# A change to a kernel

A Trainium2 kernel in raw Bass. Each change is traced through the code before it is run; then its result is given, and at the end why.

## The inputs

From the reference program:

~~~python
kernel_name = 'mk_recurrent_d1_jaxref_r8_22ec8c'
~~~

The reference program's inputs, by name, type and shape:

~~~text
L0_attn_x: float32 [4, 1024, 128]
L0_attn_Wqkv: float32 [384, 128]
L0_attn_Wout: float32 [128, 128]
L0_ffn_wqkv: float32 [2, 128, 1536]
L0_ffn_q_scale: float32 [2, 64]
L0_ffn_k_scale: float32 [2, 64]
L0_ffn_wo: float32 [2, 512, 128]
L0_ffn_ln_g: float32 [2, 128]
L0_ffn_ln_b: float32 [2, 128]
L0_ffn_w1: float32 [2, 128, 682]
L0_ffn_b1: float32 [2, 682]
L0_ffn_w2: float32 [2, 341, 128]
L0_ffn_b2: float32 [2, 128]
~~~

## The kernel

This version passes the check below. Parts that the changes do not touch are left out, as marked.

~~~python
from contextlib import ExitStack
import numpy as np
import concourse.bass as bass
from concourse import mybir
from concourse.alu_op_type import AluOpType as ALU
ACT = mybir.ActivationFunctionType
AX_X = mybir.AxisListType.X
F32 = mybir.dt.float32
F32R = mybir.dt.float32r
BF16 = mybir.dt.bfloat16
I32 = mybir.dt.int32
P = 128
BATCH, SEQ, DIM = 4, 1024, 128
TOKENS = BATCH * SEQ
TILES = TOKENS // P
TPB = SEQ // P
CHUNK = 512
CHUNKS = TOKENS // CHUNK
CPB = SEQ // CHUNK
ROW = SEQ + 1
DEPTH = 2
HEADS, HD, WIN = 8, 64, 64
INNER = HEADS * HD
HID = int(DIM * 4 * 2 / 3)
PARTS = [(c, min(P, HID - c)) for c in range(0, HID, P)]
NPART = len(PARTS)
AH, AHD, ABLK = 16, 8, 32
GROUPS, INGRP = 4, 4
BLKS = P // ABLK
VW = AHD + 1
NEG = -1e30
EPS = 1e-5
MAGIC = float(0x5F3759DF)
def live(n, k, count):
    return not isinstance(n, int) or 0 <= n + k < count
def wait(eng, sem, value):
    if not isinstance(value, int) or value > 0:
        eng.wait_ge(sem, value)
def steps(eng, first, start, stop, last, step):
    for n in range(first, start):
        step(n, n % 2)
    with eng.Fori(0, (stop - start) // 2) as it:
        for u in range(2):
            step(it * 2 + (start + u), (start + u) % 2)
    for n in range(stop, last + 1):
        step(n, n % 2)
def pairs(eng, count, body):
    body(0)
    with eng.Fori(1, count) as it:
        body(it)
def build(nc, a, out):
    with ExitStack() as ctx:
        def sb(name, shape, dt=F32):
            return ctx.enter_context(nc.sbuf_tensor(name, shape, dt))
        def sem(name):
            return ctx.enter_context(nc.semaphore(name))
        X = sb("X", [P, TOKENS])
        XS = [sb(f"XS{i}", [P, BATCH * ROW]) for i in range(2)]
        D = sb("D", [P, TOKENS])
        A_OUT = sb("A_OUT", [P, TOKENS])
# ... lines 61 to 72 left out
        raw = sb("raw", [P, 3 * INNER])
        wqkv = sb("wqkv", [P, 2, 3 * INNER], F32R)
# ... lines 75 to 78 left out
        raw1 = sb("raw1", [P, 2 * HID])
        w1 = sb("w1", [P, 2, 2 * HID], F32R)
        w2 = sb("w2", [P, NPART, DIM])
        vecs = sb("vecs", [P, 3])
        b1 = sb("b1", [P, 2 * NPART])
        bias1 = sb("bias1", [P, 2 * NPART])
# ... lines 85 to 98 left out
        V = sb("V", [P, 2, INNER])
        VB = sb("VB", [P, 2, INNER])
# ... lines 101 to 122 left out
        ps = ctx.enter_context(nc.psum_tensor("ps", [P, 8, CHUNK], F32))
# ... lines 124 to 127 left out
        ffn_in = sem("ffn_in")
# ... lines 129 to 136 left out
        wqkv_hi = sem("wqkv_hi")
        wqkv_made = sem("wqkv_made")
        w1_hi = sem("w1_hi")
        w1_made = sem("w1_made")
        bias_mm = sem("bias_mm")
# ... lines 142 to 145 left out
        ln_rstd = sem("ln_rstd")
# ... lines 147 to 149 left out
        xs_dma = sem("xs_dma")
# ... lines 151 to 153 left out
        ffn_a = sem("ffn_a")
# ... lines 155 to 157 left out
        x_new = sem("x_new")
# ... lines 159 to 187 left out
        l_kn = sem("l_kn")
# ... lines 189 to 192 left out
        l_tr = sem("l_tr")
# ... lines 194 to 206 left out
        l_y = sem("l_y")
# ... lines 208 to 212 left out
        block = ctx.enter_context(nc.Block())
        def x_before_local(L):
            return CHUNKS + L * (TILES + CHUNKS)
        def x_before_ffn(L):
            return x_before_local(L) + TILES
        N_CONST = 9
        N_FFN = 3 + NPART
        NEWTON = 12
        def rstd_before(L, j):
            return NEWTON * (1 + L * CHUNKS + j)
        def xs_before_local(L):
            return 32 * (CHUNKS + L * (TILES + CHUNKS))
        def xs_before_ffn(L):
            return xs_before_local(L) + 32 * TILES
        SPLITS_BEFORE_L = [L * TILES for L in range(DEPTH)]
        def shifted(xs, j, width):
            per = SEQ // width
            return xs[:, bass.ds((j // per) * ROW + (j % per) * width, width)]
        def part(t, j, width):
            return t[:, bass.ds(j * width, width)]
        def hd(ap):
            return ap.rearrange("p (h d) -> p h d", h=HEADS)
        @block.sync
        def _(sp):
# ... lines 237 to 243 left out
            def load_attn(L):
                sp.dma_start(raw[:], a["wqkv"][L]).then_inc(attn_in, 16)
                sp.dma_start(scales[:], a["scales"][L]).then_inc(attn_in, 16)
            def load_wo(L):
                sp.dma_start(wo[:], a["wo"][L].rearrange("(c p) n -> p c n", p=P)).then_inc(wo_in, 16)
            def load_ffn(L):
                sp.dma_start(raw1[:], a["w1"][L]).then_inc(ffn_in, 16)
                for c, (u, n) in enumerate(PARTS):
                    sp.dma_start(w2[0:n, c, :], a["w2"][L, u:u + n, :]).then_inc(ffn_in, 16)
                sp.dma_start(vecs[:], a["vecs"][L]).then_inc(ffn_in, 16)
                sp.dma_start(b1[:], a["b1"][L]).then_inc(ffn_in, 16)
            def held(value):
                return value if isinstance(value, int) else sp.snap(value)
            def copy_shifted(xs, j, width, done):
                per = SEQ // width
                col, src, done = held((j // per) * ROW + (j % per) * width), held(j * width), held(done)
                late = held(col + 1)
                sp.wait_ge(x_new, done)
                sp.dma_start(xs[0:64, bass.ds(col, width)], X[0:64, bass.ds(src, width)]).then_inc(xs_dma, 16)
                sp.dma_start(xs[64:P, bass.ds(late, width)], X[64:P, bass.ds(src, width)]).then_inc(xs_dma, 16)
            load_wo(0)
            load_ffn(0)
            sp.wait_ge(awt_made, 1)
            load_attn(0)
            with sp.Fori(0, CHUNKS) as j:
                copy_shifted(XS[0], j, CHUNK, j + 1)
            for L in range(DEPTH):
                if L + 1 < DEPTH:
                    sp.wait_ge(wqkv_made, 1 + L)
                    load_attn(L + 1)
                def back(n, par):
                    nxt = 1 - par
                    base = L * TILES
                    turned, done = held(2 * (base + n + 1)), held(base + n + 1)
                    scored, pv1 = held(2 * (base + n)), held(base + n)
                    if live(n, 0, TILES):
                        sp.wait_ge(l_tre, turned)
                        wait(sp, l_score, scored)
                        sp.dma_start(kT[:, nxt, :, 0:WIN], kT[:, par, :, P:P + WIN]).then_inc(k_prev[nxt], 16)
                        sp.wait_ge(l_ve, done)
                        sp.dma_start(VB[64:P, par, :], V[0:64, par, :]).then_inc(v_prev[par], 16)
                        wait(sp, l_o, pv1)
                        sp.dma_start(VB[0:64, nxt, :], V[64:P, par, :]).then_inc(v_prev[nxt], 16)
                    if live(n, -2, TILES):
                        copy_shifted(XS[1], n - 2, P, x_before_local(L) + n - 1)
                if L == 0:
                    sp.wait_ge(zeros_made, 2)
                    sp.wait_ge(windows_zero, 1)
                    sp.dma_start(kT[:, 0, :, 0:WIN], kT[:, 1, :, P:P + WIN]).then_inc(k_prev[0], 16)
                    sp.dma_start(VB[0:64, 0, :], V[64:P, 1, :]).then_inc(v_prev[0], 16)
                steps(sp, 0, 2, TILES, TILES + 1, back)
                sp.wait_ge(x_new, x_before_ffn(L))
                if L + 1 < DEPTH:
                    load_wo(L + 1)
                    with sp.Fori(0, CHUNKS) as j:
                        copy_shifted(XS[0], j, CHUNK, x_before_ffn(L) + 1 + j)
                    load_ffn(L + 1)
            for half in range(2):
                sp.dma_start(part(x_in, half, TOKENS // 2), part(a["xT"], half, TOKENS // 2)).then_inc(gate_x, 16)
            with sp.Fori(0, CHUNKS) as j:
                col, made = held(j * CHUNK), held(j + 1)
                sp.wait_ge(gate_out, made)
                sp.dma_start(out[:, bass.ds(col, CHUNK)], x_in[:, bass.ds(col, CHUNK)]).then_inc(stored, 16)
            sp.wait_ge(k_prev[0], 16 * (TILES * DEPTH // 2 + 1))
            sp.wait_ge(v_prev[0], 32 * TILES * DEPTH // 2 + 16)
            sp.wait_ge(stored, 16 * CHUNKS)
        @block.tensor
        def _(pe):
            def mm(o, l, r, start=True, stop=True):
                return nc.tensor.matmul(o, l, r, start=start, stop=stop, skip_group_check=True)
            def mm3(o, l_hi, l_lo, r_hi, r_lo):
                mm(o, l_hi, r_hi, True, False)
                mm(o, l_hi, r_lo, False, False)
                return mm(o, l_lo, r_hi, False, True)
            def turn(o, i):
                return nc.tensor.matmul(o, i, ident[:], is_transpose=True, start=True, stop=True,
                                        skip_group_check=True)
            def norm_stats(r, src):
                base = r * CHUNKS
                def step(j, par):
                    if live(j, 0, CHUNKS):
                        wait(pe, ln_centred, (base + j - 1) if not isinstance(j, int) or j > 1 else 0)
                        mm(ps[:, par, :], mean_w[:], src(j)).then_inc(ln_mean, 1)
                    if live(j, -1, CHUNKS):
                        pe.wait_ge(ln_squared, base + j)
                        for k in range(4):
                            last = mm(ps[:, 2, bass.ds((j - 1) * 4 + k, 1)], sq[:, 1 - par, k * P:(k + 1) * P], mean_c[:])
                        last.then_inc(ln_var, 1)
                steps(pe, 0, 2, CHUNKS, CHUNKS, step)
            def norm_bcast(n, par, base, bank):
                pe.wait_ge(ln_diag, base + n + 1)
                mm(ps[:, bank, :], ones[:], diag[:, par, :]).then_inc(ln_bcast, 1)
            pe.wait_ge(const_made, 1)
            pe.wait_ge(lnx_in, 16 * CHUNKS)
            norm_stats(0, lambda j: part(D, j, CHUNK))
            def a_project(j, par):
# ... lines 340 to 345 left out
                if live(j, 2, CHUNKS):
                    wait(pe, x_new, j + 1)
                    norm_bcast(j + 2, par, 0, 4 + par)
            pe.wait_ge(const_in, 16 * N_CONST)
# ... lines 350 to 395 left out
            for L in range(DEPTH):
# ... lines 397 to 401 left out
                def project(c, hi, lo, made):
                    mm3(ps[:, c, :], hi, lo, wqkv[:, 0, c * INNER:(c + 1) * INNER],
                        wqkv[:, 1, c * INNER:(c + 1) * INNER]).then_inc(made, 1)
                def transposed(n, par, src, ready):
                    pe.wait_ge(ready, base + n + 1)
                    for c in range(4):
                        last = turn(ps[:, 3, c * P:(c + 1) * P], src[:, par, c * P:(c + 1) * P])
                    last.then_inc(l_tr, 1)
                def local(n, par):
# ... lines 411 to 442 left out
                    if live(n, 2, TILES):
                        wait(pe, l_kn, base + n + 2)
                        project(1, *now, l_qk)
                    if live(n, 0, TILES):
# ... lines 447 to 454 left out
                    if live(n, -2, TILES):
                        if not live(n, 0, TILES):
                            pe.wait_ge(x_new, x_before_local(L) + n - 2)
                        pe.wait_ge(l_oe, base + n - 1)
                        if live(n, 0, TILES):
# ... lines 460 to 473 left out
                                    vv = (V if w else VB)[:, nxt, h * HD:(h + 1) * HD]
                                    last = mm(ps[64 * grp:64 * grp + 64, 7, s * P + 64 * w:s * P + 64 * w + 64],
                                              vv, pT[:, grp, s * P + 64 * w:s * P + 64 * w + 64])
                        last.then_inc(l_o, 1)
                def live_mask(n):
                    if isinstance(n, int):
                        return min(n % TPB, 1)
                    k = n % TPB
                    return ((k + TPB - 1) // TPB)
                steps(pe, -2, 2, TILES - 2, TILES + 1, local)
                pe.wait_ge(ffn_in, 16 * N_FFN * (L + 1))
                for c in range(2 * NPART):
                    u, n = PARTS[c % NPART]
                    u += (c // NPART) * HID
                    last = mm(ps[0:n, 7, c:c + 1], raw1[:, u:u + n], vecs[:, 1:2])
                last.then_inc(bias_mm, 1)
                pe.wait_ge(xs_dma, xs_before_ffn(L))
                pe.wait_ge(w1_made, 1 + L)
                fb, nb = L * CHUNKS, (1 + L) * CHUNKS
                def ffn(j, par):
                    def up(c):
                        if live(j, 0, CHUNKS):
                            u, n = PARTS[c]
                            for side, off in ((0, HID), (1, 0)):
                                if side == 0:
                                    wait(pe, ffn_gelu, NPART * (fb + j - 1) + c + 1)
                                else:
                                    wait(pe, ffn_hid, NPART * (fb + j - 1) + c + 1)
                                w = slice(off + u, off + u + n)
                                mm3(ps[0:n, 2 + 2 * c + side, :], w1[:, 0, w], w1[:, 1, w], split[:, par, 0, :],
                                    split[:, par, 1, :]).then_inc(ffn_a if side else ffn_g, 1)
                    if live(j, 3, CHUNKS):
                        wait(pe, ln_scaled, fb + j + 2)
                        if live(j, 2, CHUNKS):
                            pe.wait_ge(ln_rstd, rstd_before(L, j + 2) + 1)
                        mm(ps[:, 0, :], mean_w[:], shifted(XS[1], j + 3, CHUNK)).then_inc(ln_mean, 1)
                    if live(j, 0, CHUNKS):
                        pe.wait_ge(ffn_lo, fb + j + 1)
                    up(0)
                    up(1)
                    if live(j, 3, CHUNKS):
                        pe.wait_ge(ln_squared, nb + j + 4)
                        for k in range(4):
                            last = mm(ps[:, 0, k:k + 1], sq[:, 1 - par, k * P:(k + 1) * P], mean_c[:])
                        last.then_inc(ln_var, 1)
                    up(2)
                    if live(j, 2, CHUNKS):
                        if live(j, 3, CHUNKS):
                            pe.wait_ge(ln_rstd, rstd_before(L, j + 3) + 1)
                        norm_bcast(j + 2, par, nb, 0)
                    if live(j, -1, CHUNKS):
                        wait(pe, x_new, (x_before_ffn(L) + j - 1) if not isinstance(j, int) or j > 1 else 0)
                        for c, (u, n) in enumerate(PARTS):
                            pe.wait_ge(ffn_hid, NPART * (fb + j - 1) + c + 1)
                            last = mm(ps[:, 1, :], w2[0:n, c, :], hid[0:n, c, :], c == 0, c == NPART - 1)
                        last.then_inc(ffn_y, 1)
                steps(pe, -3, 3, CHUNKS - 3, CHUNKS, ffn)
        @block.scalar
        def _(act):
            def norm_stats(r):
                base = r * CHUNKS
                def step(j, par):
                    act.wait_ge(ln_centred, base + j + 1)
                    wait(act, ln_var, base + j - 1)
                    nc.scalar.activation(sq[:, par, :], part(D, j, CHUNK), ACT.Square).then_inc(ln_squared, 1)
                steps(act, 0, 2, CHUNKS, CHUNKS - 1, step)
            norm_stats(0)
            def a_project(j, par):
                act.wait_ge(x_new, j + 1)
                wait(act, a_qk_mm, 4 * (j - 1))
                nc.scalar.activation(split[:, par, 0, :], part(X, j, CHUNK), ACT.Copy).then_inc(a_hi, 1)
# ... lines 545 to 570 left out
            for L in range(DEPTH):
                base = L * TILES
                def local(n, par):
                    nxt = 1 - par
                    def square(c):
                        act.wait_ge(l_qk, 2 * (base + n + 2) + c + 1)
                        wait(act, l_norm, base + n + 2)
                        nc.scalar.activation(sq[:, c, :], ps[:, c, :], ACT.Square).then_inc(l_sq, 1)
                    def turned_probs(grp):
                        act.wait_ge(l_pT, 2 * (base + n - 1) + grp + 1)
                        nc.scalar.activation(pT[:, grp, :], ps[:, 6, :], ACT.Copy).then_inc(l_pTe, 1)
                    if live(n, 2, TILES):
                        square(0)
                    if live(n, 0, TILES):
                        act.wait_ge(l_tr, 2 * (base + n) + 1)
                        nc.scalar.activation(qT[:, par, :, :], ps[:, 3, :].rearrange("p (c t) -> p c t", c=4),
                                             ACT.Copy).then_inc(l_tre, 1)
                    if live(n, 0, TILES):
                        act.wait_ge(l_v, base + n + 1)
                        wait(act, l_o, base + n - 1)
                        if live(n, -1, TILES):
                            act.wait_ge(v_prev[nxt], 32 * ((base + n - 1) // 2 + 1))
                        nc.scalar.activation(V[:, par, :], ps[:, 2, :], ACT.Copy).then_inc(l_ve, 1)
                    if live(n, -1, TILES):
                        wait(act, l_o, base + n - 1)
                        turned_probs(0)
                    if live(n, 0, TILES):
                        act.wait_ge(l_tr, 2 * (base + n) + 2)
                        nc.scalar.activation(kT[:, par, :, WIN:WIN + P], ps[:, 3, :].rearrange("p (c t) -> p c t", c=4),
                                             ACT.Copy).then_inc(l_tre, 1)
                    if live(n, 2, TILES):
                        square(1)
                    if live(n, -1, TILES):
                        turned_probs(1)
                    if live(n, -2, TILES):
                        act.wait_ge(l_o, base + n - 1)
                        wait(act, l_y, base + n - 3)
                        nc.scalar.activation(oT[:, par, :], ps[:, 7, :], ACT.Copy).then_inc(l_oe, 1)
                    if live(n, 0, TILES):
                        for grp in range(2):
                            act.wait_ge(l_max, 2 * (base + n) + grp + 1)
                            for s in range(4):
                                nc.scalar.activation(prob[:, par, grp, s * P:(s + 1) * P],
                                                     ps[:, 4 + grp, s * P:(s + 1) * P], ACT.Exp,
                                                     bias=nmax[:, par, grp * 4 + s:grp * 4 + s + 1],
                                                     accum_out=rsum[:, par, grp * 4 + s:grp * 4 + s + 1]).then_inc(l_exp, 1)
                steps(act, -2, 4, TILES - 2, TILES + 1, local)
                fb, nb = L * CHUNKS, (1 + L) * CHUNKS
                def ffn(j, par):
                    if live(j, 3, CHUNKS):
                        act.wait_ge(ln_centred, nb + j + 4)
                        act.wait_ge(ln_var, nb + j + 2)
                        nc.scalar.activation(sq[:, 1 - par, :], part(D, j + 3, CHUNK), ACT.Square).then_inc(ln_squared, 1)
                    if live(j, 0, CHUNKS):
                        for c, (u, n) in enumerate(PARTS):
                            act.wait_ge(ffn_g, NPART * (fb + j) + c + 1)
                            wait(act, ffn_hid, NPART * (fb + j - 1) + c + 1)
                            nc.scalar.activation(gel[c][0:n, :], ps[0:n, 2 + 2 * c, :], ACT.Gelu,
                                                 bias=bias1[0:n, NPART + c:NPART + c + 1]).then_inc(ffn_gelu, 1)
                    if live(j, 2, CHUNKS):
                        act.wait_ge(ln_scaled, fb + j + 3)
                        wait(act, ffn_a, NPART * (fb + j + 1))
                        nc.scalar.activation(split[:, par, 0, :], tA[:], ACT.Copy).then_inc(ffn_hi, 1)
                act.wait_ge(w1_made, 1 + L)
                steps(act, -3, 1, CHUNKS - 3, CHUNKS - 1, ffn)
            def silu(j, par):
                act.wait_ge(x_new, x_before_ffn(DEPTH - 1) + j + 1)
                nc.scalar.activation(part(X, j, CHUNK), part(X, j, CHUNK), ACT.Silu).then_inc(gate_silu, 1)
            steps(act, 0, 0, CHUNKS, CHUNKS - 1, silu)
        @block.vector
        def _(dve):
            v = nc.vector
            def rsqrt(s, t, sem, uses, s_in, low=None):
                links = [0]
                def link(ins):
                    links[0] += 1
                    ins.then_inc(sem, 1)
                    dve.wait_ge(sem, uses * NEWTON + links[0])
# ... lines 649 to 660 left out
            def newt_u(s):
                return newt[:, 1, 0:s.shape[1]]
            def split_into(slot, src, width, made, value):
                hi, lo = split[:, slot, 0, 0:width], split[:, slot, 1, 0:width]
                v.tensor_copy(hi, src).then_inc(split_hi, 1)
                dve.wait_ge(split_hi, value + 1)
                v.tensor_tensor(lo, src, hi.bitcast(F32), ALU.subtract).then_inc(made, 1)
            def norm_stats(r, src):
                base = r * CHUNKS
                def step(j, par):
                    dve.wait_ge(ln_mean, base + j + 1)
                    v.tensor_tensor(part(D, j, CHUNK), src(j), ps[:, par, :], ALU.subtract).then_inc(ln_centred, 1)
                steps(dve, 0, 0, CHUNKS, CHUNKS - 1, step)
            def norm_rstd(r):
                dve.wait_ge(ln_var, (r + 1) * CHUNKS)
                rsqrt(rstd[:], newt[:, 0, :], ln_rstd, r, ps[:, 2, 0:TILES])
            dve.wait_ge(ones_made, 1)
            v.tensor_scalar(mean_c[:], ones[:, 0:1], 1.0 / DIM, None, ALU.mult)
            v.tensor_scalar(mean_w[:], ones[:], 1.0 / DIM, None, ALU.mult).then_inc(const_made, 1)
            def clear_first(xs):
                for b in range(BATCH):
                    last = v.memset(xs[64:P, b * ROW:b * ROW + 1], 0.0)
                last.then_inc(zeros_made, 1)
# ... lines 684 to 686 left out
            dve.wait_ge(const_in, 16 * N_CONST)
            v.tensor_copy(awt[:, 0, :], raw[:, 0:4 * P]).then_inc(awt_hi, 1)
            v.tensor_copy(ident_bf[:], ident[:])
            v.tensor_copy(lmask[:], mask_in[:, 0:2 * CHUNK])
            v.tensor_copy(amask[:], mask_in[:, 2 * CHUNK:2 * CHUNK + P])
            dve.wait_ge(awt_hi, 1)
            v.tensor_tensor(awt[:, 1, :], raw[:, 0:4 * P], awt[:, 0, :].bitcast(F32), ALU.subtract).then_inc(awt_made, 1)
            norm_rstd(0)
            def a_project(j, par):
# ... lines 696 to 702 left out
                if live(j, 1, CHUNKS):
                    dve.wait_ge(ln_bcast, j + 2)
                    v.tensor_tensor(part(X, j + 1, CHUNK), part(D, j + 1, CHUNK), ps[:, 4 + nxt, :],
                                    ALU.mult).then_inc(x_new, 1)
                rotated(0, tA)
                rotated(1, tB)
                if live(j, 1, CHUNKS):
                    dve.wait_ge(a_hi, j + 2)
                    dve.wait_ge(x_new, j + 2)
                    v.tensor_tensor(split[:, nxt, 1, :], part(X, j + 1, CHUNK), split[:, nxt, 0, :].bitcast(F32),
                                    ALU.subtract).then_inc(a_split, 1)
# ... lines 714 to 716 left out
            def a_tile(n, par):
                nxt = 1 - par
                if live(n, 1, TILES):
                    dve.wait_ge(a_score, n + 2)
                    sc = ps[:, 0:4, 0:P].rearrange("p g (h k) -> p g h k", h=INGRP)
                    v.tensor_reduce(amax[:, nxt, :], sc, AX_X, ALU.max).then_inc(a_max, 1)
                    dve.wait_ge(a_max, n + 2)
                    wait(dve, a_pT, n)
# ... lines 725 to 735 left out
                    o = ps[:, 6, 0:AH * VW].rearrange("p (h c) -> p h c", h=AH)
                    v.reciprocal(rinvA[:, par, :], o[:, :, AHD]).then_inc(a_rinv, 1)
                    dve.wait_ge(a_rinv, n + 1)
                    wait(dve, a_oT, n - 1)
                    v.tensor_tensor(oA[:, par, :].rearrange("p (h c) -> p h c", h=AH), o[:, :, 0:AHD],
                                    rinvA[:, par, :].unsqueeze(2).broadcast_to([P, AH, AHD]), ALU.mult).then_inc(a_on, 1)
            steps(dve, -1, 3, TILES - 1, TILES - 1, a_tile)
            dve.wait_ge(a_done, TILES)
            clear_first(XS[1])
            def attn_weights(L):
                dve.wait_ge(attn_in, 32 * (L + 1))
                v.tensor_copy(wqkv[:, 0, :], raw[:]).then_inc(wqkv_hi, 1)
                for i in range(2):
                    sc = scales[:, i, :].unsqueeze(1).broadcast_to([P, TPB, HD])
                    tab, rot = [t.rearrange("p i (n d) -> p i n d", d=HD) for t in (ltab, lrot)]
                    v.tensor_tensor(rot[:, 2 * i], tab[:, 2 * i], sc, ALU.mult)
                    for half in range(2):
                        d, o = slice(32 * half, 32 * half + 32), slice(32 - 32 * half, 64 - 32 * half)
                        last = v.tensor_tensor(rot[:, 2 * i + 1, :, d], tab[:, 2 * i + 1, :, d], sc[:, :, o], ALU.mult)
                dve.wait_ge(wqkv_hi, 1 + L)
                v.tensor_tensor(wqkv[:, 1, :], raw[:], wqkv[:, 0, :].bitcast(F32), ALU.subtract).then_inc(wqkv_made, 1)
            def ffn_weights(L):
                dve.wait_ge(ffn_in, 16 * N_FFN * (L + 1))
                v.tensor_scalar(w1[:, 0, :], raw1[:], vecs[:, 0:1], None, ALU.mult).then_inc(w1_hi, 1)
                dve.wait_ge(bias_mm, 1 + L)
                n_last = PARTS[-1][1]
                full = lambda t: t.rearrange("p (s c) -> p s c", s=2)[:, :, 0:NPART - 1]
                rest = lambda t: t.rearrange("p (s c) -> p s c", s=2)[0:n_last, :, NPART - 1:NPART]
                v.tensor_tensor(full(bias1[:]), full(ps[:, 7, 0:2 * NPART]), full(b1[:]), ALU.add)
                v.tensor_tensor(rest(bias1[:]), rest(ps[:, 7, 0:2 * NPART]), rest(b1[:]), ALU.add)
                dve.wait_ge(w1_hi, 1 + L)
                v.scalar_tensor_tensor(w1[:, 1, :], raw1[:], vecs[:, 0:1], w1[:, 0, :].bitcast(F32), ALU.mult,
                                       ALU.subtract).then_inc(w1_made, 1)
            attn_weights(0)
            for L in range(DEPTH):
                dve.wait_ge(wqkv_made, 1 + L)
                dve.wait_ge(xs_dma, xs_before_local(L))
                base = L * TILES
                def link(m, k, slot=0):
                    y, s, u = nt[:, 0, :], nt[:, 1, :], newt[:, 1, 0:2 * HEADS]
                    if k == 1:
                        dve.wait_ge(l_norm, base + m + 1)
                        ins = v.tensor_scalar(s, s, 1e-24, None, ALU.max)
                    else:
                        dve.wait_ge(l_newton, (base + m) * NEWTON + k - 1)
                    if k == 2:
                        ins = v.tensor_scalar(y.bitcast(I32), s.bitcast(I32), 1, None, ALU.logical_shift_right)
                    elif k == 3:
                        ins = v.tensor_scalar(y.bitcast(I32), y.bitcast(I32), -1.0, MAGIC, ALU.mult, ALU.add)
                    elif k == NEWTON:
                        ins = v.scalar_tensor_tensor(ss[:, slot, :], u, 1.5, y, ALU.add, ALU.mult)
                    elif k > 3 and k % 3 == 1:
                        ins = v.tensor_tensor(u, s, y, ALU.mult)
                    elif k > 3 and k % 3 == 2:
                        ins = v.scalar_tensor_tensor(u, u, -0.5, y, ALU.mult, ALU.mult)
                    elif k > 3:
                        ins = v.scalar_tensor_tensor(y, u, 1.5, y, ALU.add, ALU.mult)
                    ins.then_inc(l_newton, 1)
                def local(n, par):
                    nxt = 1 - par
                    def links(first, last):
                        if live(n, 2, TILES):
                            for k in range(first, last + 1):
                                link(n + 2, k)
                    def maxima(grp):
                        if live(n, 0, TILES):
                            dve.wait_ge(l_score, 2 * (base + n) + grp + 1)
                            v.tensor_reduce(nmax[:, par, 4 * grp:4 * grp + 4],
                                            ps[:, 4 + grp, :].rearrange("p (s k) -> p s k", s=4),
                                            AX_X, ALU.max, negate=True).then_inc(l_max, 1)
                    if live(n, 1, TILES):
                        wait(dve, l_km, base + n + 1)
                        dve.wait_ge(l_newton, (base + n + 2) * NEWTON)
                        v.tensor_tensor(hd(kn[:]), hd(ps[:, 1, :]),
                                        ss[:, nxt, 8:16].unsqueeze(2).broadcast_to([P, HEADS, HD]),
                                        ALU.mult).then_inc(l_kn, 1)
                        wait(dve, l_tr, 2 * (base + n) - 1)
                        dve.wait_ge(l_qm, base + n + 2)
                        v.tensor_tensor(qr[:, nxt, :], tA[:], tB[:], ALU.add).then_inc(l_qr, 1)
                    if live(n, -1, TILES):
                        dve.wait_ge(l_exp, 8 * (base + n))
                        v.reciprocal(rinv[:, nxt, 4:8], rsum[:, nxt, 4:8]).then_inc(l_rinv, 1)
                    if live(n, 2, TILES):
                        pos = ((n + 2) % TPB) * HD
                        dve.wait_ge(l_sq, 2 * (base + n + 2) + 1)
                        wait(dve, l_qr, base + n + 2)
                        v.tensor_tensor(hd(tA[:]), hd(ps[:, 0, :]), row8(0, pos, 0, HD), ALU.mult)
                        v.tensor_tensor(hd(tB[:])[:, :, 0:32], hd(ps[:, 0, :])[:, :, 32:64], row8(1, pos, 0, 32), ALU.mult)
                        v.tensor_tensor(hd(tB[:])[:, :, 32:64], hd(ps[:, 0, :])[:, :, 0:32], row8(1, pos, 32, 32),
                                        ALU.mult).then_inc(l_qm, 1)
                        v.tensor_reduce(nt[:, 1, 0:8], hd(sq[:, 0, :]), AX_X, ALU.add)
                        dve.wait_ge(l_sq, 2 * (base + n + 2) + 2)
                        v.tensor_reduce(nt[:, 1, 8:16], hd(sq[:, 1, :]), AX_X, ALU.add).then_inc(l_norm, 1)
                    links(1, 1)
                    maxima(0)
                    links(2, 2)
                    if live(n, 3, TILES):
                        wait(dve, l_v, base + n + 2)
                        split_into(nxt, shifted(XS[0], n + 3, P), P, l_split, SPLITS_BEFORE_L[L] + n + 3)
                    links(3, 4)
                    maxima(1)
                    links(5, 6)
                    if live(n, -2, TILES):
                        dve.wait_ge(l_y, base + n - 1)
                        x = part(X, n - 2, P)
                        v.tensor_tensor(x, x, ps[:, 3, 0:P], ALU.add).then_inc(x_new, 1)
                    links(7, 8)
                    links(9, 9)
                    if live(n, 0, TILES):
                        dve.wait_ge(l_exp, 8 * (base + n) + 4)
                        v.reciprocal(rinv[:, par, 0:4], rsum[:, par, 0:4]).then_inc(l_rinv, 1)
                    links(10, 11)
                    if live(n, 2, TILES):
                        wait(dve, l_qn, base + n + 1)
                        wait(dve, l_kn, base + n + 1)
                        link(n + 2, NEWTON, par)
                def row8(tab, pos, off, width):
                    return lrot[:, tab, bass.ds(pos + off, width)].unsqueeze(1).broadcast_to([P, HEADS, width])
                steps(dve, -3, 2, TILES - 4, TILES + 1, local)
                ffn_weights(L)
                if L + 1 < DEPTH:
                    attn_weights(L + 1)
                dve.wait_ge(w1_made, 1 + L)
                fb, nb = L * CHUNKS, (1 + L) * CHUNKS
                def ffn(j, par):
                    def hidden(c):
                        if live(j, -1, CHUNKS):
                            u, n = PARTS[c]
                            dve.wait_ge(ffn_gelu, NPART * (fb + j - 1) + c + 1)
                            dve.wait_ge(ffn_a, NPART * (fb + j - 1) + c + 1)
                            v.scalar_tensor_tensor(hid[0:n, c, :], ps[0:n, 3 + 2 * c, :], bias1[0:n, c:c + 1],
                                                   gel[c][0:n, :], ALU.add, ALU.mult).then_inc(ffn_hid, 1)
                    def links(first, last):
                        if live(j, 3, CHUNKS):
                            y, s, u = newt[:, 0, 0:4], newt[:, 0, 4:8], newt[:, 1, 0:4]
                            for k in range(first, last + 1):
                                if k == 1:
                                    dve.wait_ge(ln_var, nb + j + 4)
                                dve.wait_ge(ln_rstd, rstd_before(L, j + 3) + k - 1)
                                if k == 1:
                                    ins = v.tensor_scalar(s, ps[:, 0, 0:4], EPS, None, ALU.add)
                                elif k == 2:
                                    ins = v.tensor_scalar(y.bitcast(I32), s.bitcast(I32), 1, None, ALU.logical_shift_right)
                                elif k == 3:
                                    ins = v.tensor_scalar(y.bitcast(I32), y.bitcast(I32), -1.0, MAGIC, ALU.mult, ALU.add)
                                elif k % 3 == 1:
                                    ins = v.tensor_tensor(u, s, y, ALU.mult)
                                elif k % 3 == 2:
                                    ins = v.scalar_tensor_tensor(u, u, -0.5, y, ALU.mult, ALU.mult)
                                else:
                                    to = rstd[:, bass.ds((j + 3) * 4, 4)] if k == NEWTON else y
                                    ins = v.scalar_tensor_tensor(to, u, 1.5, y, ALU.add, ALU.mult)
                                ins.then_inc(ln_rstd, 1)
                    wait(dve, ffn_y, (fb + j - 1) if live(j, -1, CHUNKS) else 0)
                    hidden(0)
                    if live(j, 3, CHUNKS):
                        dve.wait_ge(ln_mean, nb + j + 4)
                        v.tensor_tensor(part(D, j + 3, CHUNK), shifted(XS[1], j + 3, CHUNK), ps[:, 0, :],
                                        ALU.subtract).then_inc(ln_centred, 1)
                    hidden(1)
                    hidden(2)
                    if live(j, -2, CHUNKS):
                        dve.wait_ge(ffn_y, fb + j - 1)
                        x = part(X, j - 2, CHUNK)
                        v.scalar_tensor_tensor(x, ps[:, 1, :], vecs[:, 2:3], x, ALU.add, ALU.add).then_inc(x_new, 1)
                    links(1, 6)
                    if live(j, 2, CHUNKS):
                        dve.wait_ge(ln_bcast, nb + j + 3)
                        wait(dve, ffn_hi, fb + j + 2)
                        wait(dve, ffn_lo, fb + j + 2)
                        v.tensor_tensor(tA[:], part(D, j + 2, CHUNK), ps[:, 0, :], ALU.mult).then_inc(ln_scaled, 1)
                    links(7, 9)
                    if live(j, 2, CHUNKS):
                        dve.wait_ge(ln_scaled, fb + j + 3)
                        dve.wait_ge(ffn_hi, fb + j + 3)
                        v.tensor_tensor(split[:, par, 1, :], tA[:], split[:, par, 0, :].bitcast(F32),
                                        ALU.subtract).then_inc(ffn_lo, 1)
                    links(10, 12)
                steps(dve, -3, 3, CHUNKS - 3, CHUNKS + 1, ffn)
            dve.wait_ge(gate_x, 32)
            def gate(j, par):
                if live(j, 0, CHUNKS):
                    dve.wait_ge(gate_silu, j + 1)
                    g = part(A_OUT, j, CHUNK)
                    v.tensor_tensor(g, g, part(X, j, CHUNK), ALU.mult).then_inc(gate_mul, 1)
                if live(j, -1, CHUNKS):
                    dve.wait_ge(gate_mul, j)
                    x = part(x_in, j - 1, CHUNK)
                    v.tensor_tensor(x, x, part(A_OUT, j - 1, CHUNK), ALU.add).then_inc(gate_out, 1)
            steps(dve, 0, 2, CHUNKS, CHUNKS, gate)
        @block.gpsimd
        def _(pool):
# ... lines 928 to 930 left out
            g.memset(kT[:, 1, :, P:P + WIN], 0.0).then_inc(windows_zero, 1)
            pool.wait_ge(const_in, 16 * N_CONST)
            for s in range(2):
                last = g.tensor_copy(vexp[:, s, :].rearrange("p (b h c) -> p b h c", h=INGRP, c=VW)[:, :, :, AHD],
                                     pmask[:].unsqueeze(1).broadcast_to([P, BLKS * GROUPS, INGRP]))
            last.then_inc(vones_made, 1)
            def norm_diag(j, slot, used):
                wait(pool, ln_bcast, used)
                g.tensor_tensor(diag[:, slot, :].rearrange("p (k t) -> p k t", k=4),
                                ident[:].unsqueeze(1).broadcast_to([P, 4, P]),
                                rstd[:, bass.ds(j * 4, 4)].unsqueeze(2).broadcast_to([P, 4, P]),
                                ALU.mult).then_inc(ln_diag, 1)
            pool.wait_ge(ln_rstd, NEWTON)
            def a_project(j, par):
                if live(j, 2, CHUNKS):
                    norm_diag(j + 2, par, j + 1)
                if live(j, 0, CHUNKS):
                    for i, (dst, s, t) in enumerate(((qA, tA, tB), (kR, kA, kB))):
                        pool.wait_ge(a_tab, 4 * j + 2 * i + 2)
                        g.tensor_tensor(part(dst, j, CHUNK), s[:], t[:], ALU.add).then_inc(a_rot, 1)
            steps(pool, -2, 0, CHUNKS - 2, CHUNKS - 1, a_project)
            pool.wait_ge(a_rot, 2 * CHUNKS)
            def a_tile(n, par):
                if live(n, 0, TILES):
                    wait(pool, a_score, n - 1)
                    g.tensor_tensor(kexp[:, par, :].rearrange("p (b h k) -> p b h k", b=BLKS, h=INGRP),
                                    part(kR, n, P).rearrange("p (b k) -> p b k", b=BLKS).unsqueeze(2)
# ... lines 958 to 961 left out
            for L in range(DEPTH):
                base = L * TILES
                def row8(tab, pos, off, width):
                    return lrot[:, tab, bass.ds(pos + off, width)].unsqueeze(1).broadcast_to([P, HEADS, width])
                def normalise(m, slot, grp):
                    pool.wait_ge(l_rinv, 2 * (base + m) + grp + 1)
                    p4 = prob[:, slot, grp, :].rearrange("p (s k) -> p s k", s=4)
                    g.tensor_tensor(p4, p4, rinv[:, slot, 4 * grp:4 * grp + 4].unsqueeze(2).broadcast_to([P, 4, P]),
                                    ALU.mult).then_inc(l_prob, 1)
                def local(n, par):
                    nxt = 1 - par
                    if live(n, -1, TILES):
                        normalise(n - 1, nxt, 1)
                    if live(n, 1, TILES):
                        pos = ((n + 1) % TPB) * HD
                        pool.wait_ge(l_qr, base + n + 2)
                        g.tensor_tensor(hd(qr[:, nxt, :]), hd(qr[:, nxt, :]),
                                        ss[:, nxt, 0:8].unsqueeze(2).broadcast_to([P, HEADS, HD]),
                                        ALU.mult).then_inc(l_qn, 1)
                        pool.wait_ge(l_kn, base + n + 2)
                        wait(pool, l_kr, base + n + 1)
                        g.tensor_tensor(hd(kA[:]), hd(kn[:]), row8(2, pos, 0, HD), ALU.mult)
                        g.tensor_tensor(hd(kB[:])[:, :, 0:32], hd(kn[:])[:, :, 32:64], row8(3, pos, 0, 32), ALU.mult)
                        g.tensor_tensor(hd(kB[:])[:, :, 32:64], hd(kn[:])[:, :, 0:32], row8(3, pos, 32, 32),
                                        ALU.mult).then_inc(l_km, 1)
                        pool.wait_ge(l_km, base + n + 2)
                        wait(pool, l_tr, 2 * (base + n))
                        g.tensor_tensor(kr[:, nxt, :], kA[:], kB[:], ALU.add).then_inc(l_kr, 1)
                    if live(n, 0, TILES):
                        normalise(n, par, 0)
                steps(pool, -1, 2, TILES - 2, TILES, local)
                def ffn_norm(j, par):
                    pool.wait_ge(ln_rstd, rstd_before(L, j + 1))
                    norm_diag(j, par, (1 + L) * CHUNKS + j - 1)
                steps(pool, 0, 0, CHUNKS, CHUNKS - 1, ffn_norm)
def shape_constants():
    f = np.float32
    c = {}
    c["ident"] = np.eye(P, dtype=f)
    i = np.arange(P) % WIN
    k = np.arange(2 * WIN)
    ok = np.where(k[None] < WIN, k[None] >= i[:, None], k[None] - WIN <= i[:, None])
    first = ok & ~((np.arange(P)[:, None] < WIN) & (k[None] < WIN))
    local = [np.tile(np.where(m, 0, NEG), (1, 4)) for m in (first, ok)]
    i, k = np.arange(P) % ABLK, np.arange(ABLK)
    c["masks"] = np.concatenate(local + [np.tile(np.where(k[None] <= i[:, None], 0, NEG), (1, INGRP))], 1).astype(f)
    p = np.arange(P)
    c["hmask"] = (p[:, None] // AHD % INGRP == np.arange(INGRP)[None]).astype(f)
    c["pmask"] = (p[:, None] // ABLK == np.arange(INGRP)[None]).astype(f)
    inv = (f(1.0) / f(10000.0) ** (np.arange(0, AHD, 2, dtype=f) / f(AHD))).astype(f)
    t = (np.arange(SEQ, dtype=f)[None] * inv[p % (AHD // 2)][:, None]).astype(f)
    sign = np.where(p % AHD < AHD // 2, -1, 1).astype(f)[:, None]
    c["arot"] = np.stack([np.cos(t), np.sin(t) * sign], 1).astype(f)
    half = np.arange(0, HD, 2, dtype=f)
    inv = (f(1.0) / f(10000.0) ** (half / f(HD))).astype(f)
    t = np.arange(SEQ, dtype=f)
    fr = (t[:, None] * inv[None]).astype(f)
    b = ((half + f(0.4 * HD)) / f(1.4 * HD)).astype(f)
    power = ((t - SEQ // 2) / f(WIN // 2)).astype(f)
    sc = (b[None] ** power[:, None]).astype(f)
    two = lambda x: np.concatenate([x, x], -1)
    cos, sin, sc = two(np.cos(fr)), np.concatenate([-np.sin(fr), np.sin(fr)], -1), two(sc)
    tabs = np.stack([cos * sc * 8, sin * sc * 8, cos / sc, sin / sc]).astype(f)
    c["ltab"] = np.ascontiguousarray(tabs.reshape(4, TPB, P, HD).transpose(2, 0, 1, 3).reshape(P, 4, TPB * HD))
    return c
def kernel(L0_attn_x, L0_attn_Wqkv, L0_attn_Wout, L0_ffn_wqkv, L0_ffn_q_scale, L0_ffn_k_scale, L0_ffn_wo,
# ... lines 1028 to 1050 left out
    ins = {n: nc.dram_tensor(f"in_{n}", x.shape, mybir.dt.from_np(x.dtype), kind="ExternalInput").ap()
           for n, x in arrays.items()}
    out = nc.dram_tensor("out_T", (DIM, TOKENS), F32, kind="ExternalOutput").ap()
# ... lines 1054 to 1057 left out
~~~

## The check

Each version is built for the chip and then run in the instruction-level simulator with its race detector on. The run must end, and the outputs must be finite and agree with the reference within bounds. A version can fail by a data race, a semaphore race, a deadlock, NaN or inf, wrong values, a read of memory that it has not written, or a refusal by the build. The simulator fills memory that was never written with NaN and refuses most reads of bytes that still belong to an earlier tile. The race detector takes semaphore waits and drains, with what follows from them, as order. Queue order serves between TensorE's matmuls and transposes, except in the row-tile case below; on another engine it does not order a compute instruction's write after an earlier compute instruction's read, whatever the distance. It also counts as data races, when nothing orders them, two engines on one PSUM bank and 32-partition quadrant, reads included; two matmuls from different row tiles of one tiling mode into one bank and quadrant; and two Pool instructions in which different Q7 cores both read or both write the same 16 partitions, the cores being counted from each operand's start partition. A wait on an engine's compute instruction covers its earlier compute instructions. Most reads of SBUF or PSUM bytes last written under another tensor's name are refused, padding included.

## Change 1, to the kernel above

~~~diff
--- before.py
+++ after.py
@@ -17,6 +17,7 @@
 CHUNK = 512
 CHUNKS = TOKENS // CHUNK
 CPB = SEQ // CHUNK
+TPC = CHUNK // P
 ROW = SEQ + 1
 DEPTH = 2
 HEADS, HD, WIN = 8, 64, 64
@@ -48,6 +49,12 @@
     body(0)
     with eng.Fori(1, count) as it:
         body(it)
+def handover(local, ffn, end=(None,) * 3):
+    for k in range(3):
+        if end[k]:
+            end[k]()
+        ffn(k - 3, (k - 3) % 2)
+        local(TILES - 1 + k, (TILES - 1 + k) % 2)
 def build(nc, a, out):
     with ExitStack() as ctx:
         def sb(name, shape, dt=F32):
@@ -254,10 +261,13 @@
                 sp.dma_start(b1[:], a["b1"][L]).then_inc(ffn_in, 16)
             def held(value):
                 return value if isinstance(value, int) else sp.snap(value)
-            def copy_shifted(xs, j, width, done):
+            def copy_shifted(xs, j, width, done, copied=None):
                 per = SEQ // width
                 col, src, done = held((j // per) * ROW + (j % per) * width), held(j * width), held(done)
                 late = held(col + 1)
+                if copied is not None:
+                    copied = held(copied)
+                    sp.wait_ge(xs_dma, copied)
                 sp.wait_ge(x_new, done)
                 sp.dma_start(xs[0:64, bass.ds(col, width)], X[0:64, bass.ds(src, width)]).then_inc(xs_dma, 16)
                 sp.dma_start(xs[64:P, bass.ds(late, width)], X[64:P, bass.ds(src, width)]).then_inc(xs_dma, 16)
@@ -285,7 +295,7 @@
                         wait(sp, l_o, pv1)
                         sp.dma_start(VB[0:64, nxt, :], V[64:P, par, :]).then_inc(v_prev[nxt], 16)
                     if live(n, -2, TILES):
-                        copy_shifted(XS[1], n - 2, P, x_before_local(L) + n - 1)
+                        copy_shifted(XS[1], n - 2, P, x_before_local(L) + n - 1, xs_before_local(L) + 32 * (n - 2))
                 if L == 0:
                     sp.wait_ge(zeros_made, 2)
                     sp.wait_ge(windows_zero, 1)
@@ -480,16 +490,16 @@
                         return min(n % TPB, 1)
                     k = n % TPB
                     return ((k + TPB - 1) // TPB)
-                steps(pe, -2, 2, TILES - 2, TILES + 1, local)
-                pe.wait_ge(ffn_in, 16 * N_FFN * (L + 1))
-                for c in range(2 * NPART):
-                    u, n = PARTS[c % NPART]
-                    u += (c // NPART) * HID
-                    last = mm(ps[0:n, 7, c:c + 1], raw1[:, u:u + n], vecs[:, 1:2])
-                last.then_inc(bias_mm, 1)
-                pe.wait_ge(xs_dma, xs_before_ffn(L))
-                pe.wait_ge(w1_made, 1 + L)
+                steps(pe, -2, 2, TILES - 2, TILES - 2, local)
                 fb, nb = L * CHUNKS, (1 + L) * CHUNKS
+                def bias():
+                    pe.wait_ge(ffn_in, 16 * N_FFN * (L + 1))
+                    pe.wait_ge(l_kn, base + TILES)
+                    for c in range(2 * NPART):
+                        u, n = PARTS[c % NPART]
+                        u += (c // NPART) * HID
+                        last = mm(ps[0:n, 1, c:c + 1], raw1[:, u:u + n], vecs[:, 1:2])
+                    last.then_inc(bias_mm, 1)
                 def ffn(j, par):
                     def up(c):
                         if live(j, 0, CHUNKS):
@@ -503,11 +513,13 @@
                                 mm3(ps[0:n, 2 + 2 * c + side, :], w1[:, 0, w], w1[:, 1, w], split[:, par, 0, :],
                                     split[:, par, 1, :]).then_inc(ffn_a if side else ffn_g, 1)
                     if live(j, 3, CHUNKS):
+                        pe.wait_ge(xs_dma, xs_before_local(L) + 32 * TPC * (j + 4))
                         wait(pe, ln_scaled, fb + j + 2)
                         if live(j, 2, CHUNKS):
                             pe.wait_ge(ln_rstd, rstd_before(L, j + 2) + 1)
                         mm(ps[:, 0, :], mean_w[:], shifted(XS[1], j + 3, CHUNK)).then_inc(ln_mean, 1)
                     if live(j, 0, CHUNKS):
+                        pe.wait_ge(w1_made, 1 + L)
                         pe.wait_ge(ffn_lo, fb + j + 1)
                     up(0)
                     up(1)
@@ -527,7 +539,8 @@
                             pe.wait_ge(ffn_hid, NPART * (fb + j - 1) + c + 1)
                             last = mm(ps[:, 1, :], w2[0:n, c, :], hid[0:n, c, :], c == 0, c == NPART - 1)
                         last.then_inc(ffn_y, 1)
-                steps(pe, -3, 3, CHUNKS - 3, CHUNKS, ffn)
+                handover(local, ffn, (bias, None, None))
+                steps(pe, 0, 3, CHUNKS - 3, CHUNKS, ffn)
         @block.scalar
         def _(act):
             def norm_stats(r):
@@ -614,7 +627,7 @@
                                                      ps[:, 4 + grp, s * P:(s + 1) * P], ACT.Exp,
                                                      bias=nmax[:, par, grp * 4 + s:grp * 4 + s + 1],
                                                      accum_out=rsum[:, par, grp * 4 + s:grp * 4 + s + 1]).then_inc(l_exp, 1)
-                steps(act, -2, 4, TILES - 2, TILES + 1, local)
+                steps(act, -2, 4, TILES - 2, TILES - 2, local)
                 fb, nb = L * CHUNKS, (1 + L) * CHUNKS
                 def ffn(j, par):
                     if live(j, 3, CHUNKS):
@@ -631,8 +644,9 @@
                         act.wait_ge(ln_scaled, fb + j + 3)
                         wait(act, ffn_a, NPART * (fb + j + 1))
                         nc.scalar.activation(split[:, par, 0, :], tA[:], ACT.Copy).then_inc(ffn_hi, 1)
+                handover(local, ffn)
                 act.wait_ge(w1_made, 1 + L)
-                steps(act, -3, 1, CHUNKS - 3, CHUNKS - 1, ffn)
+                steps(act, 0, 1, CHUNKS - 3, CHUNKS - 1, ffn)
             def silu(j, par):
                 act.wait_ge(x_new, x_before_ffn(DEPTH - 1) + j + 1)
                 nc.scalar.activation(part(X, j, CHUNK), part(X, j, CHUNK), ACT.Silu).then_inc(gate_silu, 1)
@@ -742,16 +756,17 @@
             steps(dve, -1, 3, TILES - 1, TILES - 1, a_tile)
             dve.wait_ge(a_done, TILES)
             clear_first(XS[1])
-            def attn_weights(L):
+            def attn_tables(L):
                 dve.wait_ge(attn_in, 32 * (L + 1))
-                v.tensor_copy(wqkv[:, 0, :], raw[:]).then_inc(wqkv_hi, 1)
                 for i in range(2):
                     sc = scales[:, i, :].unsqueeze(1).broadcast_to([P, TPB, HD])
                     tab, rot = [t.rearrange("p i (n d) -> p i n d", d=HD) for t in (ltab, lrot)]
                     v.tensor_tensor(rot[:, 2 * i], tab[:, 2 * i], sc, ALU.mult)
                     for half in range(2):
                         d, o = slice(32 * half, 32 * half + 32), slice(32 - 32 * half, 64 - 32 * half)
-                        last = v.tensor_tensor(rot[:, 2 * i + 1, :, d], tab[:, 2 * i + 1, :, d], sc[:, :, o], ALU.mult)
+                        v.tensor_tensor(rot[:, 2 * i + 1, :, d], tab[:, 2 * i + 1, :, d], sc[:, :, o], ALU.mult)
+            def attn_weights(L):
+                v.tensor_copy(wqkv[:, 0, :], raw[:]).then_inc(wqkv_hi, 1)
                 dve.wait_ge(wqkv_hi, 1 + L)
                 v.tensor_tensor(wqkv[:, 1, :], raw[:], wqkv[:, 0, :].bitcast(F32), ALU.subtract).then_inc(wqkv_made, 1)
             def ffn_weights(L):
@@ -761,11 +776,12 @@
                 n_last = PARTS[-1][1]
                 full = lambda t: t.rearrange("p (s c) -> p s c", s=2)[:, :, 0:NPART - 1]
                 rest = lambda t: t.rearrange("p (s c) -> p s c", s=2)[0:n_last, :, NPART - 1:NPART]
-                v.tensor_tensor(full(bias1[:]), full(ps[:, 7, 0:2 * NPART]), full(b1[:]), ALU.add)
-                v.tensor_tensor(rest(bias1[:]), rest(ps[:, 7, 0:2 * NPART]), rest(b1[:]), ALU.add)
+                v.tensor_tensor(full(bias1[:]), full(ps[:, 1, 0:2 * NPART]), full(b1[:]), ALU.add)
+                v.tensor_tensor(rest(bias1[:]), rest(ps[:, 1, 0:2 * NPART]), rest(b1[:]), ALU.add)
                 dve.wait_ge(w1_hi, 1 + L)
                 v.scalar_tensor_tensor(w1[:, 1, :], raw1[:], vecs[:, 0:1], w1[:, 0, :].bitcast(F32), ALU.mult,
                                        ALU.subtract).then_inc(w1_made, 1)
+            attn_tables(0)
             attn_weights(0)
             for L in range(DEPTH):
                 dve.wait_ge(wqkv_made, 1 + L)
@@ -851,11 +867,7 @@
                         link(n + 2, NEWTON, par)
                 def row8(tab, pos, off, width):
                     return lrot[:, tab, bass.ds(pos + off, width)].unsqueeze(1).broadcast_to([P, HEADS, width])
-                steps(dve, -3, 2, TILES - 4, TILES + 1, local)
-                ffn_weights(L)
-                if L + 1 < DEPTH:
-                    attn_weights(L + 1)
-                dve.wait_ge(w1_made, 1 + L)
+                steps(dve, -3, 2, TILES - 4, TILES - 2, local)
                 fb, nb = L * CHUNKS, (1 + L) * CHUNKS
                 def ffn(j, par):
                     def hidden(c):
@@ -911,7 +923,16 @@
                         v.tensor_tensor(split[:, par, 1, :], tA[:], split[:, par, 0, :].bitcast(F32),
                                         ALU.subtract).then_inc(ffn_lo, 1)
                     links(10, 12)
-                steps(dve, -3, 3, CHUNKS - 3, CHUNKS + 1, ffn)
+                handover(local, ffn, (None, None, lambda: ffn_weights(L)))
+                dve.wait_ge(w1_made, 1 + L)
+                steps(dve, 0, 3, CHUNKS - 3, CHUNKS - 3, ffn)
+                if L + 1 < DEPTH:
+                    attn_tables(L + 1)
+                ffn(CHUNKS - 2, 0)
+                if L + 1 < DEPTH:
+                    attn_weights(L + 1)
+                for j in range(CHUNKS - 1, CHUNKS + 2):
+                    ffn(j, j % 2)
             dve.wait_ge(gate_x, 32)
             def gate(j, par):
                 if live(j, 0, CHUNKS):
@@ -989,11 +1010,14 @@
                         g.tensor_tensor(kr[:, nxt, :], kA[:], kB[:], ALU.add).then_inc(l_kr, 1)
                     if live(n, 0, TILES):
                         normalise(n, par, 0)
-                steps(pool, -1, 2, TILES - 2, TILES, local)
                 def ffn_norm(j, par):
-                    pool.wait_ge(ln_rstd, rstd_before(L, j + 1))
-                    norm_diag(j, par, (1 + L) * CHUNKS + j - 1)
-                steps(pool, 0, 0, CHUNKS, CHUNKS - 1, ffn_norm)
+                    if live(j, 2, CHUNKS):
+                        pool.wait_ge(l_tr, 2 * (base + TILES))
+                        pool.wait_ge(ln_rstd, rstd_before(L, j + 3))
+                        norm_diag(j + 2, par, (1 + L) * CHUNKS + j + 1)
+                steps(pool, -1, 2, TILES - 2, TILES - 2, local)
+                handover(local, ffn_norm)
+                steps(pool, 0, 0, CHUNKS - 2, CHUNKS - 3, ffn_norm)
 def shape_constants():
     f = np.float32
     c = {}
~~~

### Trace

1. The diff in order.
- `TPC = 4` and `handover` are new. For k=0,1,2 `handover` runs `end[k]`, then `ffn(-3..-1)`, then `local(31..33)`.
- SP: `copy_shifted` may first wait on `xs_dma`. The XS[1] copies pass `xs_before_local(L) + 32*(n-2)`.
- PE: `local` steps stop at 30. The bias matmuls move from bank 7 to bank 1 behind `l_kn`. The wait `xs_dma >= xs_before_ffn(L)` is removed; each `ffn` with a live j+3 waits for a partial count. `w1_made` is waited under `live(j, 0)`.
- ACT: handover comes first, then `w1_made`, then `ffn` 0..7.
- DVE: `attn_tables` is split off and moved between ffn(5) and ffn(6), with `attn_weights` after ffn(6). `ffn_weights` reads bank 1 and runs before ffn(-1).
- Pool: `ffn_norm` is shifted by two and waits on `l_tr`.

2. Trip counts, with TILES=32, CHUNKS=8 and NPART=3.
- PE local: -2..1, loop 2..29, then 30, then 31..33. PE ffn: -3..-1, 0..2, loop 3..4, 5..8.
- ACT local: -2..3, loop 4..29, then 30, then 31..33. ACT ffn: 0, loop 1..4, 5..7.
- DVE local: -3..1, loop 2..27, 28..30, 31..33. DVE ffn: 0..2, loop 3..4, 5, 6, 7..9.
- Pool `ffn_norm` makes chunks 0 and 1 in the handover and chunks 2..7 for j=0..5.
- Every old index is still visited once, with its old parity.

3. Can `xs_dma` reach a partial count before the needed copies land? The Trainium skill's DMA page warns that DMAs sharing a semaphore can fill one another's count. Here copy n-2 is issued only after all earlier copies have counted in full, so a single pair is in flight. At j=-3 PE waits for +128, which is tiles 0..3 complete. At j=0 it waits for +512, tiles 0..15. At j=4 it waits for +1024, all tiles. Chunk 1's late column 512 comes from tile 3, which is included, and later copies write columns that chunk 0 does not read.

4. Are banks 0 and 1 free for the bias and for ffn(-3)? `pe.wait_ge(l_kn, base + TILES)` is met by DVE local(30), which reads bank 1 for tile 31. DVE's earlier `l_qm` instructions read bank 0, and its `l_sq` waits cover both ACT squares. Both banks are released. Bank 1 is next written by `ffn_y` at j=1, behind an `ffn_hid` that DVE posts after `ffn_weights`.

5. Shared scratch.
- `sq[:, 0]` in ACT ffn(-3): `ln_centred` from DVE comes after the tile 31 reductions in local(29).
- `newt`: `links` in local(31..33) are not live, and DVE waited for `l_newton` at (base+32)*12.
- `tA` in DVE ffn(-2): last read by the `l_qr` add in local(30). The waits on `ln_var` and `ln_rstd` follow a later DVE instruction, so that read is covered.
- `split[:, 0]`: ACT local(31) waits `l_v >= base+32` before ACT ffn(-2) writes it.
- `diag`: the buffer's declaration is left out. Pool waits `l_tr >= 2*(base+32)`, so even storage shared with `qr` or `kr` would have been consumed.

6. Do the engines wait in a circle? PE ffn(-3) needs DVE to finish local(30), which needs score groups of tile 30. The score lines are among those left out; the indices `2 * (base + n) + grp + 1`, used in local(n) by DVE, fit PE emitting them in its local(30). From there `ln_mean`, `ln_centred`, `ln_squared`, `ln_var` and `ln_rstd` chain forward. In the third round DVE `ffn_weights` needs `bias_mm`, posted long before; PE ffn(-1) needs `ln_rstd` from DVE ffn(-1); ACT ffn(-1) needs `ln_scaled`; PE local(33) then needs `l_oe` from ACT local(33). No cycle appears in the printed lines.

7. Moved tables. `attn_tables(1)` overwrites `lrot` after ffn(5). Pool's last reads precede `l_km`/`l_kr` of tile 31, which PE consumed before the `l_y` that DVE local(33) awaits. DVE's own reads are covered by its wait `l_qm >= base+32`. `wqkv` is rewritten after the same `l_y`, hence after all projections. SP reloads `raw` and `scales` only after `wqkv_made`, which follows both readers.

8. Banks 2..7 at PE ffn(0). `up(0)` writes `ps[0:n, 2 + 2 * c + side, :]`, so banks 2 and 3; `up(1)` takes 4 and 5, `up(2)` takes 6 and 7. Bank 2 was last read by the V copy in ACT local(31); PE's `ffn_lo >= fb+1` follows `ffn_hi` from ACT ffn(-2), which is later on ACT. That one is ordered.

9. Bank 3's last reader is DVE local(33): `dve.wait_ge(l_y, base + n - 1)`, then `v.tensor_tensor(x, x, ps[:, 3, 0:P], ALU.add)` for tile 31, incrementing `x_new`. Which PE wait covers that read before `up(0)`, side 1, writes bank 3? The waits PE meets from local(33) on:
- `x_new >= x_before_local(L) + 31`: tile 30, DVE local(32).
- `xs_dma >= +512`: tiles 0..15 only.
- `ln_scaled >= fb+2`: DVE ffn(-1).
- `ln_rstd >= rstd_before(L, 2) + 1`: link 1 in DVE ffn(-1).
- `w1_made >= 1+L`: before DVE ffn(-1).
- `ffn_lo >= fb+1`: DVE ffn(-2).
- `ffn_gelu` and `ffn_hid` at 3*(fb-1)+1: for L=0 that is -2, so `wait` emits nothing; for L=1 it is 22, a layer 0 value.

DVE runs ffn(-1) and only then local(33). Every DVE event in the list is therefore earlier than the add.

10. Could an earlier line have closed it? The removed `pe.wait_ge(xs_dma, xs_before_ffn(L))` required tile 31's copy, which SP issues only after `x_new` counts tile 31. Its replacement demands all 32 tiles only at j=4. At j=0 nothing printed stands between the add and the write. PE issues the y matmul, one mean matmul and three bank 2 matmuls, then writes partitions 0..127 of bank 3, while DVE may still be reading it. The skill's PSUM page says hardware does not arbitrate two engines on one bank and quadrant; it raises an error.

11. Remaining places. Bank 7 is released by `l_oe`, which PE awaits before y of tile 31. Banks 4 and 5 were read by DVE maxima and ACT exps in local(31), before DVE ffn(-2) and ACT ffn(-2), and so before `ffn_lo`. Bank 6's last `turned_probs` read, ACT local(32), precedes the same `l_oe`.

12. Weighing. One fault stands: PE's first `up(0)` side 1 matmul and DVE's final residual add of tile 31 share bank 3 with no ordering, first in layer 0. Ordering, not timing, decides it for the race detector, so it should be reported however the run falls. The forecast is a data race on PSUM bank 3.

Verdict before the run: it fails with a data race (chance of passing: 5 in 100).

### Result

The version failed with a data race.

~~~text
PsumBankConflict: PSUM bank conflict (core 0): DVE READ(ps) and the earlier PE WRITE(ps) both use PSUM bank 3, partitions 0-31, and nothing orders them: the earlier instruction is PE instruction #3662 and engine DVE is only synchronized with PE instructions through #3655.
Prior Instruction I-1752 :  PE Matmult out=[dt.float32@ps_set+1536:[[4096, 128], [1, 512]]] in=[dt.float32r@split_set:[[2048, 128], [1, 512]], dt.float32r@w1_set+682:[[1364, 128], [1, 128]]] start_tensor_calc=False stop_tensor_calc=True tile_size=(128, 128) tile_position=(0, 0)  update:S[ffn_a]++1
Current Instruction I-5229 : DVE TensorTensor wait:S[l_y]>=32 out=[dt.float32@X_set+3968:[[4096, 128], [1, 128]]] in=[dt.float32@X_set+3968:[[4096, 128], [1, 128]], dt.float32@ps_set+1536:[[4096, 128], [1, 128]]] op=AluOpType.add  update:S[x_new]++1
~~~

## Trying a fix

Steps 9 and 10 found this: PE #3662 is the first `ffn_a` write of bank 3, DVE's `l_y>=32` add its last reader. PE needs tile 31's `xs_dma` count before `ffn(0)`; that wait also keeps `XS[0]` copies from filling the j=4 count.

~~~diff
--- before.py
+++ after.py
@@ -541,4 +541,5 @@
                         last.then_inc(ffn_y, 1)
                 handover(local, ffn, (bias, None, None))
+                pe.wait_ge(xs_dma, xs_before_ffn(L))
                 steps(pe, 0, 3, CHUNKS - 3, CHUNKS, ffn)
         @block.scalar
~~~

Tile 31's copy is issued only after its add counts in `x_new`, so the full `xs_dma` count orders bank 3. PE has issued `local(33)` by then, so `l_y` is already on its way and no circle forms. Next-layer copies need `ffn_y` from `ffn(1)`, after this wait, so they cannot disturb it or the j=4 count. The overlapped handover stays. The remaining risk is reuse hidden in left-out storage declarations or a later fault that this race masked. Chance of passing: 87 in 100.

The patched version passed the check.

The run confirms that ordering `ffn(0)` after tile 31's copy ends the bank 3 race and that no circle forms; the patched version was not run on a chip. It cures the fault. It gives up part of the partial counts: none from `ffn(0)` on can let PE start before all copies land. "PE needs" that count is too strong for bank 3 alone, where `x_new` at `x_before_ffn(L)` would do, with an SP wait guarding the j=4 count.

## Why change 1 failed

The check's text decides it: two engines on one PSUM bank and quadrant need an order. Before the change `w1_made` gave it too, since `ffn_weights` ran after `local(33)`. A chip could be harmed: the Trainium skill's PSUM page says a collision raises an error and spoils data, and a matmul that lands first overwrites y. The `xs_dma` count has its own rule: an uncounted increment must be ordered after the wait or after the counted increments.

The trace in hindsight. Step 9 decided it, with step 10 on the removed wait. Step 3 is false at j=4 of layer 0: SP's XS[0] chunk copies pass no `copied`, and chunks 0 and 1 may be issued once DVE `ffn(2)` and `ffn(3)` post `x_new`. They can add to `xs_dma` while tile 31's pair is still in flight, so +1024 does not prove that all tiles have landed. The failing run does not report this. In the patched version the full count is reached before PE `ffn(0)`, and those copies come after it through `ffn_y`; no run tested that part alone.

Step 9's list of PE waits omits `pe.wait_ge(l_oe, base + n - 1)`, but ACT posts that from `local(33)`, which awaits no DVE event later than `ffn(-1)`, so the conclusion holds. Step 10's count fits the ids: one mean matmul plus three on bank 2 plus three on bank 3 makes 7 = 3662 − 3655, so #3655 is likely the last y matmul. The y lines, the scores of step 6 and the `diag` declaration of step 5 were left out. The failing run does not settle step 6's absence of a circle for its remainder; the patched version ran to its end.

To carry over. When two phases are interleaved or a wait is dropped or weakened, list the last reader on each engine of each PSUM bank the next phase writes, and check that some wait of the writer covers an event at or after that read. Then check which later increments can fill the partial counts.
